# A change to a kernel

A Trainium2 kernel in raw Bass. Each change is traced through the code before it is run; then its result is given, and at the end why.

## The inputs

From the reference program:

~~~python
kernel_name = 'mk_adaln_d1_jaxref_r4_0bc225'
~~~

The reference program's inputs, by name, type and shape:

~~~text
L0_attn_x: float32 [8, 2048, 256]
L0_attn_w_qkv: float32 [256, 1536]
L0_attn_b_qkv: float32 [1536]
L0_attn_w_fc: float32 [512, 256]
L0_attn_b_fc: float32 [256]
L0_attn_gamma: float32 [256]
L0_attn_beta: float32 [256]
L0_ffn_W_r: float32 [256, 256]
L0_ffn_W_k: float32 [256, 256]
L0_ffn_W_v: float32 [256, 256]
L0_ffn_mu_r: float32 [256]
L0_ffn_mu_k: float32 [256]
L0_c: float32 [8, 256]
L0_wmod: float32 [256, 1536]
~~~

## The kernel

This version passes the check below. Parts that the changes do not touch are left out, as marked.

~~~python
from contextlib import ExitStack
import concourse.bass as bass
from concourse import mybir
F32 = mybir.dt.float32
ALU = mybir.AluOpType
ACT = mybir.ActivationFunctionType
AX = mybir.AxisListType.X
P = 128
def adaln_block(nc, x, w_qkv, b_qkv, w_fc, b_fc, gamma, beta, w_r, w_k, w_v, mu_r, mu_k, c, wmod, out):
    B, L, D = x.shape
    HD = w_fc.shape[0]
    DX = 64
    H = HD // DX
    KD = D // P
    NP = H // 2
    CT = 512
    CH = L // CT
    NT = CT // P
    LAST = D - 1
    QK = 2 * HD
    SM_SCALE = float(DX) ** -0.5
    EPS_LN, EPS_ATT = 1e-5, 1e-6
# ... lines 23 to 25 left out
    with ExitStack() as ctx:
        def sb(name, shape):
            return ctx.enter_context(nc.sbuf_tensor(name, shape, F32))
        def bank(name):
            return ctx.enter_context(nc.psum_tensor(name, [P, 512], F32))
        def sem(name):
            return ctx.enter_context(nc.semaphore(name))
        gram = bank("gram")
        tr = [bank(f"tr{h}") for h in range(KD)]
        att = [bank(f"att{q}") for q in range(2)]
        work = [bank(f"work{w}") for w in range(3)]
        ident = sb("ident", [P, P])
# ... lines 38 to 55 left out
        scratch = nc.dram_tensor("row_scratch", [B, 4 * D + QK + D], F32)
# ... lines 57 to 84 left out
        sq_junk = ctx.enter_context(nc.sbuf_tensor("sq_junk", [P, NT, D], mybir.dt.bfloat16))
# ... lines 86 to 103 left out
        NR = 5 * D + QK
# ... lines 105 to 130 left out
        w_copied = sem("w_copied")
        row8_stored = sem("row8_stored")
        rows_loaded = sem("rows_loaded")
        edge_loaded = sem("edge_loaded")
        now_ready = sem("now_ready")
        prep_step = sem("prep_step")
        qk_ready = sem("qk_ready")
        wv_step = sem("wv_step")
        wv_ready = sem("wv_ready")
        gram_done = sem("gram_done")
        g_up_ready = sem("g_up_ready")
        gram_turned = sem("gram_turned")
        g_ready = sem("g_ready")
        gq_done = sem("gq_done")
        gq_ready = sem("gq_ready")
        score_done = sem("score_done")
        sm_step = sem("sm_step")
        s_dif_ready = sem("s_dif_ready")
        exp_done = sem("exp_done")
        attn_ready = sem("attn_ready")
        pv_done = sem("pv_done")
        pv_ready = sem("pv_ready")
        m_done = sem("m_done")
        m_ready = sem("m_ready")
        x_loaded = [sem(f"x_loaded{j}") for j in range(CH)]
        st_a_done = sem("st_a_done")
        ag_a_step = sem("ag_a_step")
        rs_a_ready = sem("rs_a_ready")
        z_ready = sem("z_ready")
        z_turned = sem("z_turned")
        z_t_ready = sem("z_t_ready")
        xb_ready = sem("xb_ready")
        att_done = sem("att_done")
        ssq_ready = sem("ssq_ready")
        ve_o_done = sem("ve_o_done")
        rs_o_ready = sem("rs_o_ready")
        t_done = sem("t_done")
        x2_ready = sem("x2_ready")
        st_2_done = sem("st_2_done")
        ag_2_step = sem("ag_2_step")
# ... lines 171 to 174 left out
        h2_ready = sem("h2_ready")
        dif_done = sem("dif_done")
        xk_ready = sem("xk_ready")
        xr_ready = sem("xr_ready")
# ... lines 179 to 187 left out
        def wait_past(eng, semaphore, count):
            if not isinstance(count, int) or count > 0:
                eng.wait_ge(semaphore, count)
        block = ctx.enter_context(nc.Block())
        @block.sync
        def _(sp):
            def load_x(b, j):
                sp.dma_start(x_in[:, j], x_v[b, j]).then_inc(x_loaded[j], 16)
            def load_rows(b):
                src = scratch[b, 0:4 * D].partition_broadcast(P)
                sp.dma_start(rows[:].rearrange("p r d -> p (r d)"), src).then_inc(rows_loaded, 16)
                sp.dma_start(wqk_aug[P - 1:P, KD - 1, :], scratch[b, 4 * D:4 * D + QK].unsqueeze(0)).then_inc(edge_loaded, 16)
                sp.dma_start(res[P - 1:P, KD - 1, :], scratch[b, 4 * D + QK:5 * D + QK].unsqueeze(0)).then_inc(edge_loaded, 16)
            def next_x(b, j):
                sp.wait_ge(z_ready, CH * (b - 1) + j + 1)
                sp.wait_ge(xb_ready, CH * (b - 1) + j + 1)
                load_x(b, j)
            def next_rows(b):
                sp.wait_ge(xb_ready, CH * b)
                sp.wait_ge(now_ready, b)
                sp.wait_ge(m_ready, b)
                load_rows(b)
            def store_y(b, j):
                sp.wait_ge(y_ready, CH * b + j + 1)
                sp.dma_start(out_v[b, j], y[:, j % 2]).then_inc(y_stored[j % 2], 16)
            def row_steps(b):
                next_rows(b + 1)
                next_x(b + 2, 0)
                next_x(b + 2, 1)
                store_y(b, 0)
                next_x(b + 2, 2)
                next_x(b + 2, 3)
                for j in range(1, CH):
                    store_y(b, j)
            sp.dma_start(c_sb, c).then_inc(c_loaded, 16)
            sp.dma_start(wmod_sb, wmod.rearrange("(k p) n -> p k n", p=P)).then_inc(wmod_loaded, 16)
            for j in range(CH):
                load_x(0, j)
            sp.dma_start(w_ffn[:, 0], w_r.rearrange("(k p) n -> p k n", p=P)).then_inc(ffn_loaded, 16)
            sp.dma_start(w_ffn[:, 1], w_k.rearrange("(k p) n -> p k n", p=P)).then_inc(ffn_loaded, 16)
            sp.dma_start(w_ffn[:, 2], w_v.rearrange("(k p) n -> p k n", p=P)).then_inc(ffn_loaded, 16)
            sp.wait_ge(row8_ready, 1)
            sp.dma_start(scratch[:, :], row8).then_inc(row8_stored, 16)
            sp.wait_ge(row8_stored, 16)
            load_rows(0)
            for j in range(CH):
                next_x(1, j)
            row_steps(0)
            with sp.Fori(1, B - 2) as b:
                row_steps(b)
            next_rows(B - 1)
            for b in (B - 2, B - 1):
                for j in range(CH):
                    store_y(b, j)
            for s in range(2):
                sp.wait_ge(y_stored[s], 16 * B * CH // 2)
        @block.gpsimd
        def _(pool):
            def build_constants():
                nc.gpsimd.memset(ident[:], 0.0).then_inc(pool_step, 1)
                nc.gpsimd.memset(ident_c[:], -1.0 / D).then_inc(pool_step, 1)
                nc.gpsimd.memset(last_c[:], -1.0 / D).then_inc(pool_step, 1)
                pool.wait_ge(pool_step, 3)
                nc.gpsimd.affine_select(out=ident[:], in_=ident[:], compare_op=ALU.not_equal, fill=1.0, base=0,
                                        pattern=[[-1, P]], channel_multiplier=1).then_inc(ident_ready, 1)
# ... lines 253 to 264 left out
            def layernorm_factors(i, st, ag, st_done, ag_step, ready, eps):
# ... lines 266 to 274 left out
                nc.gpsimd.tensor_tensor(ag[:, 4], ag[:, 4], quarter[:], ALU.mult).then_inc(ag_step, 1)
                pool.wait_ge(ag_step, 4 * i + 3)
                nc.gpsimd.tensor_tensor(ag[:, 6], ag[:, 4], ag[:, 5], ALU.add).then_inc(ag_step, 1)
                pool.wait_ge(ag_step, 4 * i + 4)
                nc.gpsimd.tensor_tensor(ag[:, 7], ag[:, 6], neg_half[:], ALU.pow).then_inc(ready, 1)
            def rstd_a(b, j):
                layernorm_factors(CH * b + j, st_a[:, j], ag_a[:, j], st_a_done, ag_a_step, rs_a_ready, EPS_LN)
            def rstd_2(b, j):
                i, ag = CH * b + j, ag_2[:, j % 2]
                layernorm_factors(i, st_2[:, j % 2], ag, st_2_done, ag_2_step, rs_2_step, EPS_LN)
                nc.gpsimd.tensor_tensor(ag[:, 0], ag[:, 3], minus_one[:], ALU.mult).then_inc(rs_2_step, 1)
                pool.wait_ge(rs_2_step, 2 * i + 2)
                nc.gpsimd.tensor_tensor(ag[:, 1], ag[:, 0], ag[:, 7], ALU.mult).then_inc(rs_2_ready, 1)
            def rstd_o(b, j):
                i, s = CH * b + j, j % 2
                pool.wait_ge(ssq_ready, i + 1)
                nc.gpsimd.tensor_tensor(ve_o[:, s], ssq[:, s], eps_att[:], ALU.add).then_inc(ve_o_done, 1)
                pool.wait_ge(ve_o_done, i + 1)
                nc.gpsimd.tensor_tensor(rs_o[:, s], ve_o[:, s], neg_half[:], ALU.pow).then_inc(rs_o_ready, 1)
            def make_xb(b, j, first=False):
                pool.wait_ge(x_loaded[j], 16 * (b + 1))
                pool.wait_ge(rows_loaded, 16 * (b + 1))
                if not first:
                    pool.wait_ge(x2_ready, CH * (b - 1) + j + 1)
                nc.gpsimd.tensor_tensor(xb[:, j], x_in[:, j], rows[:, 2].unsqueeze(1).to_broadcast([P, NT, D]),
                                        ALU.add).then_inc(xb_ready, 1)
            def prep_wv(b):
                pool.wait_ge(rows_loaded, 16 * (b + 1))
                wait_past(pool, m_ready, b)
                nc.gpsimd.tensor_tensor(wv_mod[:], wv_t[:], rows[:, 0].unsqueeze(1).to_broadcast([P, NP, D]),
                                        ALU.mult).then_inc(wv_step, 1)
                pool.wait_ge(wv_step, b + 1)
                nc.gpsimd.tensor_tensor(wv_aug[:, :, 0:LAST], wv_mod[:, :, 0:LAST],
                                        wv_mod[:, :, LAST:D].to_broadcast([P, NP, LAST]), ALU.subtract)
                nc.gpsimd.tensor_copy(wv_aug[:, :, LAST], vb_col[:, :, b]).then_inc(wv_ready, 1)
            def add_y(b, j):
                i, s = CH * b + j, j % 2
                pool.wait_ge(ro_ready, 2 * i + 2)
                nc.gpsimd.tensor_tensor(y[:, s], y[:, s], x2[:, j], ALU.add).then_inc(y_ready, 1)
            def row_steps(b, last):
                n = b + 1
                for j in range(CH):
                    if not last and j == 0:
                        rstd_a(n, 0)
                        rstd_a(n, 1)
                    if j > 1:
                        add_y(b, j - 2)
                    rstd_o(b, j)
                    rstd_2(b, j)
                    if not last:
                        if j + 2 < CH:
                            rstd_a(n, j + 2)
                        make_xb(n, j)
                        if j == 1:
                            prep_wv(n)
                add_y(b, CH - 2)
                add_y(b, CH - 1)
            build_constants()
            for j in range(CH):
                rstd_a(0, j)
            pool.wait_ge(w_copied, 5)
            pool.wait_ge(vb_ready, 1)
            prep_wv(0)
            for j in range(CH):
                make_xb(0, j, first=True)
            row_steps(0, False)
            with pool.Fori(1, B - 1) as b:
                row_steps(b, False)
            row_steps(B - 1, True)
        @block.scalar
        def _(act):
            def load_weights():
                act.dma_start(wqkv_sb[:], w_qkv.rearrange("(k p) n -> p k n", p=P)).then_inc(wqkv_loaded, 16)
                act.dma_start(bqk8, b_qkv[0:QK].partition_broadcast(B)).then_inc(small_loaded, 16)
                act.dma_start(gamma8, gamma.partition_broadcast(B)).then_inc(small_loaded, 16)
                act.dma_start(beta8, beta.partition_broadcast(B)).then_inc(small_loaded, 16)
                act.dma_start(bfc8, b_fc.partition_broadcast(B)).then_inc(small_loaded, 16)
                act.dma_start(wqk_last[:], w_qkv[LAST, 0:QK].partition_broadcast(P)).then_inc(small_loaded, 16)
                with nc.allow_non_contiguous_dma(reason="three short vectors onto partitions"):
                    act.dma_start(bv_col[:], b_qkv[QK:3 * HD].rearrange("(n p) -> p n", p=P)).then_inc(small_loaded, 16)
                    act.dma_start(mu_col[:, 0], mu_r.rearrange("(k p) -> p k", p=P)).then_inc(small_loaded, 16)
                    act.dma_start(mu_col[:, 1], mu_k.rearrange("(k p) -> p k", p=P)).then_inc(small_loaded, 16)
                act.dma_start(wfc_c[:], w_fc.rearrange("(n p) d -> p n d", p=P)).then_inc(wfc_loaded, 16)
            def setup():
                act.wait_ge(c_turned, 1)
                nc.scalar.activation(th_c[:], work[0][:, 0:KD * B], ACT.Tanh, scale=0.5).then_inc(c_tanh, 1)
                for n, (dst, src) in enumerate([
                        (wv_t[:, 0:2], gram), (wv_t[:, 2:4], att[0]),
                        (w_ffn_t[:, 0], work[0]), (w_ffn_t[:, 1], work[1]), (w_ffn_t[:, 2], work[2])]):
                    act.wait_ge(w_turned, n + 1)
                    nc.scalar.activation(dst.rearrange("p a d -> p (a d)"), src[:], ACT.Copy).then_inc(w_copied, 1)
            def copy_z_t(b, j):
                i = CH * b + j
                for h in range(KD):
                    act.wait_ge(z_turned, 2 * i + h + 1)
                    nc.scalar.activation(z_t[:, j, h], tr[h][:], ACT.Copy).then_inc(z_t_ready, 1)
            def copy_gram(b):
                act.wait_ge(gram_done, b + 1)
                nc.scalar.activation(g_sb[:, 0], gram[:, 0:D], ACT.Copy)
                nc.scalar.activation(g_sb[:, 1, P:D], gram[:, D:D + P], ACT.Copy).then_inc(g_up_ready, 1)
            def copy_gram_low(b):
                act.wait_ge(gram_turned, b + 1)
                nc.scalar.activation(g_sb[:, 1, 0:P], gram[:, D + P:2 * D], ACT.Copy).then_inc(g_ready, 1)
            def copy_gq(b):
                for m in range(KD):
                    act.wait_ge(gq_done, 2 * b + m + 1)
                    nc.scalar.activation(gq[:, m], att[m][:], ACT.Copy).then_inc(gq_ready, 1)
            def exps(b):
                act.wait_ge(s_dif_ready, b + 1)
                nc.scalar.activation(s_exp[:], s_dif[:], ACT.Exp, scale=SM_SCALE).then_inc(exp_done, 1)
            def copy_pv(b):
                for g in range(2):
                    act.wait_ge(pv_done, 2 * b + g + 1)
                    nc.scalar.activation(pv_t[:, 2 * g:2 * g + 2].rearrange("p n d -> p (n d)"), att[g][:],
                                         ACT.Copy).then_inc(pv_ready, 1)
            def squares(b, j):
                i, s = CH * b + j, j % 2
                for t in range(NT):
                    if t % 2 == 0:
                        act.wait_ge(att_done, 2 * i + t // 2 + 1)
                    sq = nc.scalar.activation(sq_junk[:, t], att[t // 2][:, (t % 2) * D:(t % 2 + 1) * D], ACT.Square,
                                              scale=float(D) ** -0.5, accum_out=ssq[:, s, t:t + 1])
                sq.then_inc(ssq_ready, 1)
            def copy_h2(b, j):
                i = CH * b + j
                for h in range(KD):
                    act.wait_ge(z2_turned, 2 * i + h + 1)
                    nc.scalar.activation(h2t[:, h, 1 + j * CT:1 + (j + 1) * CT], tr[h][:], ACT.Identity,
                                         bias=mod_now[:, h:h + 1], scale=mod_now[:, 2 + h:3 + h]).then_inc(h2_ready, 1)
            def k_and_r(b, j):
                i = CH * b + j
                for h in range(KD):
                    act.wait_ge(k_done, 2 * i + h + 1)
                    nc.scalar.activation(k_act[:, h], work[h][:], ACT.Relu).then_inc(k_pos_ready, 1)
                act.wait_ge(k_pos_ready, 2 * i + 2)
                nc.scalar.activation(k_act[:], k_act[:], ACT.Square).then_inc(k_act_ready, 1)
                for q in range(2):
                    act.wait_ge(r_done, 2 * i + q + 1)
                    nc.scalar.activation(th_r[:, 2 * q:2 * q + 2].rearrange("p t d -> p (t d)"), work[2 - 2 * q][:],
                                         ACT.Tanh, scale=0.5).then_inc(th_ready, 1)
            def make_z2(b, j):
                i, s = CH * b + j, j % 2
                act.wait_ge(rs_2_ready, i + 1)
                for t in range(NT):
                    ins = nc.scalar.activation(z2[:, t], x2[:, j, t], ACT.Identity, bias=ag_2[:, s, 1, t:t + 1],
                                               scale=ag_2[:, s, 7, t:t + 1])
                ins.then_inc(z2_ready, 1)
            def row_steps(b, last):
                n = b + 1
                for j in range(CH):
                    squares(b, j)
                    if j:
                        copy_h2(b, j - 1)
                    if not last:
                        copy_z_t(n, j)
                        if j == CH - 1:
                            copy_gram(n)
                    if j:
                        k_and_r(b, j - 1)
                    if not last and j == CH - 1:
                        copy_gram_low(n)
                    make_z2(b, j)
                copy_h2(b, CH - 1)
                if not last:
                    copy_gq(n)
                    exps(n)
                k_and_r(b, CH - 1)
                if not last:
                    copy_pv(n)
            load_weights()
            setup()
            for j in range(CH):
                copy_z_t(0, j)
            copy_gram(0)
            copy_gram_low(0)
            copy_gq(0)
            exps(0)
            copy_pv(0)
            row_steps(0, False)
            with act.Fori(1, B - 1) as b:
                row_steps(b, False)
            row_steps(B - 1, True)
        @block.vector
        def _(dve):
            def setup():
                dve.wait_ge(c_tanh, 1)
                nc.vector.scalar_tensor_tensor(silu_u[:], th_c[:], 1.0, work[0][:, 0:KD * B], ALU.add,
                                               ALU.mult).then_inc(row8_step, 1)
                dve.wait_ge(row8_step, 1)
                nc.vector.tensor_scalar(silu[:], silu_u[:], 0.5, None, ALU.mult).then_inc(silu_ready, 1)
                dve.wait_ge(mod_done, 1)
# ... lines 466 to 473 left out
                for n, src in enumerate((work[1][0:B, 0:D], work[2][0:B, D:2 * D])):
                    size, sign = tmp8[:, 2 * n], tmp8[:, 2 * n + 1]
                    nc.vector.tensor_scalar(sign, src, -1.0, None, ALU.mult).then_inc(row8_step, 1)
                    dve.wait_ge(row8_step, steps + 1)
                    nc.vector.tensor_tensor(size, sign, src, ALU.max).then_inc(row8_step, 1)
                    dve.wait_ge(row8_step, steps + 2)
                    nc.vector.tensor_scalar(sign, src, 0.0, 2.0, ALU.is_ge, ALU.mult).then_inc(row8_step, 1)
                    nc.vector.tensor_scalar(size, size, 0.25, None, ALU.max).then_inc(row8_step, 1)
                    dve.wait_ge(row8_step, steps + 4)
                    nc.vector.scalar_tensor_tensor(size, sign, -1.0, size, ALU.add, ALU.mult).then_inc(row8_step, 1)
# ... lines 484 to 511 left out
                ins.then_inc(fc_ready, 1)
            def stats_a(b, j):
                i = CH * b + j
                dve.wait_ge(x_loaded[j], 16 * (b + 1))
                for t in range(NT):
                    ins = nc.vector.bn_stats(st_a[:, j, t], x_in[:, j, t])
                ins.then_inc(st_a_done, 1)
            def make_z(b, j, first=False):
                i = CH * b + j
                dve.wait_ge(rs_a_ready, i + 1)
                if not (first and j < 2):
                    dve.wait_ge(z_turned, 2 * (i - 2) + 2)
                for t in range(NT):
                    ins = nc.vector.tensor_scalar(z[:, j % 2, t, 0:LAST], x_in[:, j, t, 0:LAST], ag_a[:, j, 3, t:t + 1],
                                                  ag_a[:, j, 7, t:t + 1], ALU.subtract, ALU.mult)
                ins.then_inc(z_ready, 1)
            def make_x2(b, j):
                i, s = CH * b + j, j % 2
                wait_past(dve, xr_ready, i)
                dve.wait_ge(rs_o_ready, i + 1)
                for t in range(NT):
                    ins = nc.vector.scalar_tensor_tensor(t_buf[:, t], att[t // 2][:, (t % 2) * D:(t % 2 + 1) * D],
                                                         rs_o[:, s, t:t + 1], g_row[:], ALU.mult, ALU.mult)
                ins.then_inc(t_done, 1)
                dve.wait_ge(t_done, i + 1)
                dve.wait_ge(xb_ready, i + 1)
                nc.vector.tensor_tensor(x2[:, j], t_buf[:], xb[:, j], ALU.add).then_inc(x2_ready, 1)
            def stats_2(b, j):
                i, s = CH * b + j, j % 2
                dve.wait_ge(x2_ready, i + 1)
                for t in range(NT):
                    ins = nc.vector.bn_stats(st_2[:, s, t], x2[:, j, t])
                ins.then_inc(st_2_done, 1)
            def mix(b, j):
                i = CH * b + j
                dve.wait_ge(h2_ready, 2 * i + 2)
                prev = h2t[:, :, j * CT:(j + 1) * CT]
                nc.vector.tensor_tensor(dif, h2t[:, :, 1 + j * CT:1 + (j + 1) * CT], prev, ALU.subtract).then_inc(dif_done, 1)
                dve.wait_ge(dif_done, i + 1)
                for n, (dst, ready) in enumerate(((xk, xk_ready), (xr, xr_ready))):
                    for h in range(KD):
                        ins = nc.vector.scalar_tensor_tensor(dst[:, h], dif[:, h], mu_col[:, 1 - n, h:h + 1], prev[:, h],
                                                             ALU.mult, ALU.add)
                    ins.then_inc(ready, 1)
            def gate_o(b, j):
                i, s = CH * b + j, j % 2
                wait_past(dve, y_stored[s], 16 * (2 * b + j // 2))
                dve.wait_ge(th_ready, 2 * i + 2)
                for q in range(2):
                    dve.wait_ge(o_done, 2 * i + q + 1)
                    nc.vector.scalar_tensor_tensor(y[:, s, 2 * q:2 * q + 2].rearrange("p t d -> p (t d)"),
                                                   th_r[:, 2 * q:2 * q + 2].rearrange("p t d -> p (t d)"), 1.0,
                                                   work[1 + q][:], ALU.add, ALU.mult).then_inc(ro_ready, 1)
            def take_rows(b):
                nc.vector.tensor_copy(g_row[:], rows[:, 1])
                nc.vector.tensor_copy(mod_now[:], mod_col[:, 4:8, b])
                nc.vector.tensor_tensor(wvf[:], w_ffn_t[:, 2], rows[:, 3].unsqueeze(1).to_broadcast([P, KD, D]),
                                        ALU.mult).then_inc(now_ready, 1)
                dve.wait_ge(now_ready, b + 1)
            def prep_qk(b):
                dve.wait_ge(rows_loaded, 16 * (b + 1))
                nc.vector.tensor_scalar(neg_d[:], rows[:, 0, LAST:D], -1.0, None, ALU.mult).then_inc(prep_step, 1)
                nc.vector.tensor_copy(d_now[:], mod_col[:, 2:4, b]).then_inc(prep_step, 1)
                dve.wait_ge(prep_step, 4 * b + 2)
                nc.vector.tensor_scalar(wqk_l[:], wqk_last[:], neg_d[:], None, ALU.mult).then_inc(prep_step, 1)
                for k in range(KD):
                    ins = nc.vector.tensor_scalar(res_d[:, k], ident_c[:, k], d_now[:, k:k + 1], None, ALU.mult)
                ins.then_inc(prep_step, 1)
                dve.wait_ge(prep_step, 4 * b + 4)
                for k in range(KD):
                    n = P if k < KD - 1 else P - 1
                    nc.vector.scalar_tensor_tensor(wqk_aug[0:n, k], wqkv_sb[0:n, k, 0:QK], d_now[0:n, k:k + 1],
                                                   wqk_l[0:n], ALU.mult, ALU.add)
                    ins = nc.vector.scalar_tensor_tensor(res[0:n, k], last_c[0:n], neg_d[0:n], res_d[0:n, k],
                                                         ALU.mult, ALU.add)
                ins.then_inc(qk_ready, 1)
            def softmax_dif(b):
                dve.wait_ge(score_done, b + 1)
                for g in range(2):
                    lo = g * DX
                    block = gram[lo:lo + DX, :].rearrange("p (n e) -> p n e", n=NP)[:, :, lo:lo + DX]
                    nc.vector.tensor_reduce(s_max[lo:lo + DX], block, AX, ALU.max).then_inc(sm_step, 1)
                dve.wait_ge(sm_step, 4 * b + 2)
                for g in range(2):
                    lo = g * DX
                    block = gram[lo:lo + DX, :].rearrange("p (n e) -> p n e", n=NP)[:, :, lo:lo + DX]
                    ins = nc.vector.tensor_tensor(s_dif[lo:lo + DX], block,
                                                  s_max[lo:lo + DX].unsqueeze(2).to_broadcast([DX, NP, DX]), ALU.subtract)
                ins.then_inc(s_dif_ready, 1)
            def softmax_norm(b):
                dve.wait_ge(exp_done, b + 1)
                nc.vector.tensor_reduce(s_sum[:], s_exp[:], AX, ALU.add).then_inc(sm_step, 1)
                dve.wait_ge(sm_step, 4 * b + 3)
                nc.vector.reciprocal(s_inv[:], s_sum[:]).then_inc(sm_step, 1)
                dve.wait_ge(sm_step, 4 * b + 4)
                for g in range(2):
                    lo = g * DX
                    ins = nc.vector.tensor_tensor(attn[lo:lo + DX, :, lo:lo + DX], s_exp[lo:lo + DX],
                                                  s_inv[lo:lo + DX].unsqueeze(2).to_broadcast([DX, NP, DX]), ALU.mult)
                ins.then_inc(attn_ready, 1)
            def make_m(b):
                dve.wait_ge(m_done, b + 1)
                dve.wait_ge(edge_loaded, 32 * (b + 1))
                nc.vector.tensor_tensor(m_sb[:].rearrange("p k d -> p (k d)"), gram[:],
                                        res[:].rearrange("p k d -> p (k d)"), ALU.add).then_inc(m_ready, 1)
            def row_steps(b, last):
                n = b + 1
                for j in range(CH):
                    if j > 1:
                        gate_o(b, j - 2)
                    if not last:
                        if j == 0:
                            stats_a(n, 0)
                            stats_a(n, 1)
                        elif j + 1 < CH:
                            stats_a(n, j + 1)
                    if j == 0:
                        take_rows(b)
                    if not last:
                        if j == 0:
                            make_z(n, 0)
                        if j + 1 < CH and j:
                            make_z(n, j + 1)
                    if j:
                        mix(b, j - 1)
                    make_x2(b, j)
                    stats_2(b, j)
                    if not last and j == 0:
                        make_z(n, 1)
                        prep_qk(n)
                gate_o(b, CH - 2)
                mix(b, CH - 1)
                if not last:
                    softmax_dif(n)
                    softmax_norm(n)
                gate_o(b, CH - 1)
                if not last:
                    make_m(n)
            setup()
            dve.wait_ge(const_ready, 10)
            dve.wait_ge(wqkv_loaded, 16)
            dve.wait_ge(w_copied, 5)
            stats_a(0, 0)
            stats_a(0, 1)
            make_z(0, 0, first=True)
            stats_a(0, 2)
            make_z(0, 1, first=True)
            stats_a(0, 3)
            prep_qk(0)
            make_z(0, 2, first=True)
            make_z(0, 3, first=True)
            softmax_dif(0)
            softmax_norm(0)
            make_m(0)
            row_steps(0, False)
            with dve.Fori(1, B - 1) as b:
                row_steps(b, False)
            row_steps(B - 1, True)
        @block.tensor
        def _(pe):
            mm = nc.tensor.matmul
            def setup():
                pe.wait_ge(ident_ready, 1)
                pe.wait_ge(c_loaded, 16)
                for k in range(KD):
                    ins = nc.tensor.transpose(work[0][:, k * B:(k + 1) * B], c_sb[:, k * P:(k + 1) * P], ident[0:B, 0:B])
                ins.then_inc(c_turned, 1)
                pe.wait_ge(silu_ready, 1)
                pe.wait_ge(wmod_loaded, 16)
                for n in range(3):
                    for k in range(KD):
                        mm(work[n][0:B, :], silu[:, k * B:(k + 1) * B], wmod_sb[:, k, n * 512:(n + 1) * 512],
                           start=(k == 0), stop=(k == KD - 1))
                for n, m in enumerate((0, 1, 2, 3, 6, 7, 8, 9)):
                    for k in range(KD):
                        ins = mm(att[0][:, n * B:(n + 1) * B], wmod_sb[:, k, m * P:(m + 1) * P], silu[:, k * B:(k + 1) * B],
                                 start=(k == 0), stop=(k == KD - 1))
                ins.then_inc(mod_done, 1)
                pe.wait_ge(mod_col_ready, 1)
                pe.wait_ge(wqkv_loaded, 16)
                for g in range(2):
                    for k in range(KD):
                        mm(tr[g][0:B, :], mod_col[:, k, :], wqkv_sb[:, k, g * HD:(g + 1) * HD],
                           start=(k == 0), stop=(k == KD - 1))
                for p in range(NP):
                    for k in range(KD):
                        ins = mm(att[1][:, p * B:(p + 1) * B], wqkv_sb[:, k, QK + p * P:QK + (p + 1) * P], mod_col[:, k, :],
                                 start=(k == 0), stop=(k == KD - 1))
                ins.then_inc(bias_done, 1)
                for g, dst in enumerate((gram, att[0])):
                    for n in range(2):
                        p = 2 * g + n
                        for k in range(KD):
                            ins = nc.tensor.transpose(dst[:, n * D + k * P:n * D + (k + 1) * P],
                                                      wqkv_sb[:, k, QK + p * P:QK + (p + 1) * P], ident[:])
                    ins.then_inc(w_turned, 1)
                pe.wait_ge(ffn_loaded, 48)
                pe.wait_ge(row8_ready, 1)
                for n in range(3):
                    for ch in range(KD):
                        for dh in range(KD):
                            ins = nc.tensor.transpose(work[n][:, ch * D + dh * P:ch * D + (dh + 1) * P],
                                                      w_ffn[:, n, dh, ch * P:(ch + 1) * P], ident[:])
                    ins.then_inc(w_turned, 1)
            def gram_and_turn(b, j, first=False):
                i = CH * b + j
                pe.wait_ge(z_ready, i + 1)
                if j == 0 and not first:
                    pe.wait_ge(m_ready, b)
                for t in range(NT):
                    for k in range(KD):
                        ins = mm(gram[:, k * D:(k + 1) * D - k * P], z[:, j % 2, t, k * P:(k + 1) * P], z[:, j % 2, t, k * P:D],
                                 start=(j == 0 and t == 0 and k == 0), stop=(j == CH - 1 and t == NT - 1),
                                 skip_group_check=True)
                if j == CH - 1:
                    ins.then_inc(gram_done, 1)
                if first:
                    if j:
                        pe.wait_ge(z_t_ready, 2 * j)
                else:
                    wait_past(pe, h2_ready, 2 * (CH * (b - 1) + j))
                for h in range(KD):
                    for t in range(NT):
                        ins = nc.tensor.transpose(tr[h][:, t * P:(t + 1) * P], z[:, j % 2, t, h * P:(h + 1) * P], ident[:])
                    ins.then_inc(z_turned, 1)
            def attention(b, j):
                i = CH * b + j
                pe.wait_ge(m_ready, b + 1)
                pe.wait_ge(z_t_ready, 2 * i + 2)
                wait_past(pe, t_done, i)
                for q in range(2):
                    for t in (2 * q, 2 * q + 1):
                        for k in range(KD):
                            ins = mm(att[q][:, (t % 2) * D:(t % 2 + 1) * D], z_t[:, j, k, t * P:(t + 1) * P], m_sb[:, k],
                                     start=(k == 0), stop=(k == KD - 1))
                    ins.then_inc(att_done, 1)
            def turn_z2(b, j, last):
                i = CH * b + j
                pe.wait_ge(z2_ready, i + 1)
                if not last:
                    pe.wait_ge(z_t_ready, 2 * (i + CH) + 2)
                else:
                    wait_past(pe, h2_ready, 2 * i)
                for h in range(KD):
                    for t in range(NT):
                        ins = nc.tensor.transpose(tr[h][:, t * P:(t + 1) * P], z2[:, t, h * P:(h + 1) * P], ident[:])
                    ins.then_inc(z2_turned, 1)
            def ffn_in(b, j):
                i = CH * b + j
                pe.wait_ge(xk_ready, i + 1)
                wait_past(pe, th_ready, 2 * i)
                for dh in range(KD):
                    if dh == 1:
                        wait_past(pe, ro_ready, 2 * i - 1)
                    for ch in range(KD):
                        ins = mm(work[dh][:], w_ffn_t[:, 1, ch, dh * P:(dh + 1) * P], xk[:, ch], start=(ch == 0), stop=(ch == KD - 1))
                    ins.then_inc(k_done, 1)
                pe.wait_ge(xr_ready, i + 1)
                for q in range(2):
                    if q == 0:
                        wait_past(pe, ro_ready, 2 * i)
                    else:
                        pe.wait_ge(k_pos_ready, 2 * i + 1)
                    for t in (2 * q, 2 * q + 1):
                        for ch in range(KD):
                            ins = mm(work[2 - 2 * q][:, (t % 2) * D:(t % 2 + 1) * D], xr[:, ch, t * P:(t + 1) * P],
                                     w_ffn_t[:, 0, ch], start=(ch == 0), stop=(ch == KD - 1))
                    ins.then_inc(r_done, 1)
            def ffn_out(b, j):
                i = CH * b + j
                pe.wait_ge(now_ready, b + 1)
                pe.wait_ge(k_act_ready, i + 1)
                for q in range(2):
                    if q == 1:
                        pe.wait_ge(th_ready, 2 * i + 1)
                    for t in (2 * q, 2 * q + 1):
                        for ch in range(KD):
                            ins = mm(work[1 + q][:, (t % 2) * D:(t % 2 + 1) * D], k_act[:, ch, t * P:(t + 1) * P], wvf[:, ch],
                                     start=(ch == 0), stop=(ch == KD - 1))
                    ins.then_inc(o_done, 1)
            def turn_gram(b):
                pe.wait_ge(g_up_ready, b + 1)
                nc.tensor.transpose(gram[:, D + P:2 * D], g_sb[:, 0, P:D], ident[:]).then_inc(gram_turned, 1)
            def gram_q(b):
                pe.wait_ge(g_ready, b + 1)
                pe.wait_ge(qk_ready, b + 1)
                pe.wait_ge(edge_loaded, 32 * (b + 1))
                wait_past(pe, t_done, CH * b)
                for m in range(KD):
                    for k in range(KD):
                        ins = mm(att[m][:], g_sb[:, k, m * P:(m + 1) * P], wqk_aug[:, k, 0:HD], start=(k == 0), stop=(k == KD - 1))
                    ins.then_inc(gq_done, 1)
            def scores(b):
                pe.wait_ge(gq_ready, 2 * b + 2)
                for p in range(NP):
                    for m in range(KD):
                        ins = mm(gram[:, p * P:(p + 1) * P], gq[:, m, p * P:(p + 1) * P], wqk_aug[:, m, HD + p * P:HD + (p + 1) * P],
                                 start=(m == 0), stop=(m == KD - 1))
                ins.then_inc(score_done, 1)
            def wv_attn(b):
                pe.wait_ge(attn_ready, b + 1)
                pe.wait_ge(wv_ready, b + 1)
                for p in range(NP):
                    ins = mm(att[p // 2][:, (p % 2) * D:(p % 2 + 1) * D], attn[:, p], wv_aug[:, p], start=True, stop=True)
                    if p % 2:
                        ins.then_inc(pv_done, 1)
            def make_m(b):
                pe.wait_ge(pv_ready, 2 * b + 2)
                for k in range(KD):
                    for p in range(NP):
                        ins = mm(gram[:, k * D:(k + 1) * D], pv_t[:, p, k * P:(k + 1) * P], wfc_c[:, p], start=(p == 0), stop=(p == NP - 1))
                ins.then_inc(m_done, 1)
            def row_steps(b, last):
                n = b + 1
                for j in range(CH):
                    attention(b, j)
                    if j:
                        turn_z2(b, j - 1, last)
                    if not last:
                        gram_and_turn(n, j)
                    if j:
                        ffn_in(b, j - 1)
                    if not last and j == CH - 1:
                        turn_gram(n)
                    if j:
                        ffn_out(b, j - 1)
                turn_z2(b, CH - 1, last)
                if not last:
                    gram_q(n)
                    scores(n)
                ffn_in(b, CH - 1)
                if not last:
                    wv_attn(n)
                ffn_out(b, CH - 1)
                if not last:
                    make_m(n)
            setup()
            pe.wait_ge(w_copied, 5)
            for j in range(CH):
                gram_and_turn(0, j, first=True)
            turn_gram(0)
            gram_q(0)
            scores(0)
            wv_attn(0)
            pe.wait_ge(fc_ready, 1)
            make_m(0)
            row_steps(0, False)
            with pe.Fori(1, B - 1) as b:
                row_steps(b, False)
            row_steps(B - 1, True)
_INS = ['L0_attn_x', 'L0_attn_w_qkv', 'L0_attn_b_qkv', 'L0_attn_w_fc', 'L0_attn_b_fc', 'L0_attn_gamma', 'L0_attn_beta',
        'L0_ffn_W_r', 'L0_ffn_W_k', 'L0_ffn_W_v', 'L0_ffn_mu_r', 'L0_ffn_mu_k', 'L0_c', 'L0_wmod']
def kernel(**inputs):
# ... lines 865 to 870 left out
    for name in _INS:
        a = _np.ascontiguousarray(inputs[name])
        arrays[f"in_{name}_dram"] = a
        args.append(nc.dram_tensor(f"in_{name}_dram", a.shape, _mybir.dt.from_np(a.dtype), kind="ExternalInput").ap())
    shape = arrays["in_L0_attn_x_dram"].shape
    args.append(nc.dram_tensor("out_0_dram", shape, _mybir.dt.float32, kind="ExternalOutput").ap())
# ... lines 877 to 880 left out
~~~

## The check

Each version is built for the chip and then run in the instruction-level simulator with its race detector on. The run must end, and the outputs must be finite and agree with the reference within bounds. A version can fail by a data race, a semaphore race, a deadlock, NaN or inf, wrong values, a read of memory that it has not written, or a refusal by the build. The simulator fills memory that was never written with NaN and refuses most reads of bytes that still belong to an earlier tile.

## Change 1, to the kernel above

~~~diff
--- before.py
+++ after.py
@@ -137,7 +137,6 @@
         qk_ready = sem("qk_ready")
         wv_step = sem("wv_step")
         wv_ready = sem("wv_ready")
-        gram_done = sem("gram_done")
         g_up_ready = sem("g_up_ready")
         gram_turned = sem("gram_turned")
         g_ready = sem("g_ready")
@@ -158,6 +157,7 @@
         rs_a_ready = sem("rs_a_ready")
         z_ready = sem("z_ready")
         z_turned = sem("z_turned")
+        z_used = sem("z_used")
         z_t_ready = sem("z_t_ready")
         xb_ready = sem("xb_ready")
         att_done = sem("att_done")
@@ -214,8 +214,8 @@
                 next_rows(b + 1)
                 next_x(b + 2, 0)
                 next_x(b + 2, 1)
+                next_x(b + 2, 2)
                 store_y(b, 0)
-                next_x(b + 2, 2)
                 next_x(b + 2, 3)
                 for j in range(1, CH):
                     store_y(b, j)
@@ -311,24 +311,36 @@
                 i, s = CH * b + j, j % 2
                 pool.wait_ge(ro_ready, 2 * i + 2)
                 nc.gpsimd.tensor_tensor(y[:, s], y[:, s], x2[:, j], ALU.add).then_inc(y_ready, 1)
-            def row_steps(b, last):
+            def row_steps(b, near, far):
                 n = b + 1
-                for j in range(CH):
-                    if not last and j == 0:
-                        rstd_a(n, 0)
-                        rstd_a(n, 1)
-                    if j > 1:
-                        add_y(b, j - 2)
-                    rstd_o(b, j)
-                    rstd_2(b, j)
-                    if not last:
-                        if j + 2 < CH:
-                            rstd_a(n, j + 2)
-                        make_xb(n, j)
-                        if j == 1:
-                            prep_wv(n)
-                add_y(b, CH - 2)
-                add_y(b, CH - 1)
+                rstd_o(b, 0)
+                rstd_2(b, 0)
+                rstd_o(b, 1)
+                if near:
+                    make_xb(n, 0)
+                rstd_2(b, 1)
+                rstd_o(b, 2)
+                if near:
+                    make_xb(n, 1)
+                rstd_2(b, 2)
+                if near:
+                    make_xb(n, 2)
+                add_y(b, 0)
+                rstd_o(b, 3)
+                rstd_2(b, 3)
+                if near:
+                    make_xb(n, 3)
+                if far:
+                    rstd_a(n + 1, 0)
+                    rstd_a(n + 1, 1)
+                if near:
+                    prep_wv(n)
+                add_y(b, 1)
+                if far:
+                    rstd_a(n + 1, 2)
+                    rstd_a(n + 1, 3)
+                add_y(b, 2)
+                add_y(b, 3)
             build_constants()
             for j in range(CH):
                 rstd_a(0, j)
@@ -337,10 +349,13 @@
             prep_wv(0)
             for j in range(CH):
                 make_xb(0, j, first=True)
-            row_steps(0, False)
-            with pool.Fori(1, B - 1) as b:
-                row_steps(b, False)
-            row_steps(B - 1, True)
+            for j in range(CH):
+                rstd_a(1, j)
+            row_steps(0, True, True)
+            with pool.Fori(1, B - 2) as b:
+                row_steps(b, True, True)
+            row_steps(B - 2, True, False)
+            row_steps(B - 1, False, False)
         @block.scalar
         def _(act):
             def load_weights():
@@ -369,7 +384,7 @@
                     act.wait_ge(z_turned, 2 * i + h + 1)
                     nc.scalar.activation(z_t[:, j, h], tr[h][:], ACT.Copy).then_inc(z_t_ready, 1)
             def copy_gram(b):
-                act.wait_ge(gram_done, b + 1)
+                act.wait_ge(z_used, CH * (b + 1))
                 nc.scalar.activation(g_sb[:, 0], gram[:, 0:D], ACT.Copy)
                 nc.scalar.activation(g_sb[:, 1, P:D], gram[:, D:D + P], ACT.Copy).then_inc(g_up_ready, 1)
             def copy_gram_low(b):
@@ -419,28 +434,31 @@
                     ins = nc.scalar.activation(z2[:, t], x2[:, j, t], ACT.Identity, bias=ag_2[:, s, 1, t:t + 1],
                                                scale=ag_2[:, s, 7, t:t + 1])
                 ins.then_inc(z2_ready, 1)
-            def row_steps(b, last):
+            def row_steps(b, near):
                 n = b + 1
                 for j in range(CH):
                     squares(b, j)
+                    if near:
+                        copy_z_t(n, j)
+                    if j:
+                        make_z2(b, j - 1)
+                    if near and j == CH - 1:
+                        copy_gram(n)
+                    if j > 1:
+                        k_and_r(b, j - 2)
+                    if near and j == CH - 1:
+                        copy_gram_low(n)
                     if j:
                         copy_h2(b, j - 1)
-                    if not last:
-                        copy_z_t(n, j)
-                        if j == CH - 1:
-                            copy_gram(n)
-                    if j:
-                        k_and_r(b, j - 1)
-                    if not last and j == CH - 1:
-                        copy_gram_low(n)
-                    make_z2(b, j)
+                make_z2(b, CH - 1)
+                if near:
+                    copy_gq(n)
+                k_and_r(b, CH - 2)
                 copy_h2(b, CH - 1)
-                if not last:
-                    copy_gq(n)
+                if near:
                     exps(n)
+                    copy_pv(n)
                 k_and_r(b, CH - 1)
-                if not last:
-                    copy_pv(n)
             load_weights()
             setup()
             for j in range(CH):
@@ -450,10 +468,10 @@
             copy_gq(0)
             exps(0)
             copy_pv(0)
-            row_steps(0, False)
+            row_steps(0, True)
             with act.Fori(1, B - 1) as b:
-                row_steps(b, False)
-            row_steps(B - 1, True)
+                row_steps(b, True)
+            row_steps(B - 1, False)
         @block.vector
         def _(dve):
             def setup():
@@ -520,7 +538,7 @@
                 i = CH * b + j
                 dve.wait_ge(rs_a_ready, i + 1)
                 if not (first and j < 2):
-                    dve.wait_ge(z_turned, 2 * (i - 2) + 2)
+                    dve.wait_ge(z_used, i - 1)
                 for t in range(NT):
                     ins = nc.vector.tensor_scalar(z[:, j % 2, t, 0:LAST], x_in[:, j, t, 0:LAST], ag_a[:, j, 3, t:t + 1],
                                                   ag_a[:, j, 7, t:t + 1], ALU.subtract, ALU.mult)
@@ -614,39 +632,44 @@
                 dve.wait_ge(edge_loaded, 32 * (b + 1))
                 nc.vector.tensor_tensor(m_sb[:].rearrange("p k d -> p (k d)"), gram[:],
                                         res[:].rearrange("p k d -> p (k d)"), ALU.add).then_inc(m_ready, 1)
-            def row_steps(b, last):
+            def row_steps(b, near, far):
                 n = b + 1
-                for j in range(CH):
-                    if j > 1:
-                        gate_o(b, j - 2)
-                    if not last:
-                        if j == 0:
-                            stats_a(n, 0)
-                            stats_a(n, 1)
-                        elif j + 1 < CH:
-                            stats_a(n, j + 1)
-                    if j == 0:
-                        take_rows(b)
-                    if not last:
-                        if j == 0:
-                            make_z(n, 0)
-                        if j + 1 < CH and j:
-                            make_z(n, j + 1)
-                    if j:
-                        mix(b, j - 1)
-                    make_x2(b, j)
-                    stats_2(b, j)
-                    if not last and j == 0:
-                        make_z(n, 1)
-                        prep_qk(n)
-                gate_o(b, CH - 2)
-                mix(b, CH - 1)
-                if not last:
+                take_rows(b)
+                make_x2(b, 0)
+                stats_2(b, 0)
+                if near:
+                    make_z(n, 2)
+                make_x2(b, 1)
+                stats_2(b, 1)
+                mix(b, 0)
+                if near:
+                    make_z(n, 3)
+                make_x2(b, 2)
+                stats_2(b, 2)
+                if near:
+                    prep_qk(n)
+                mix(b, 1)
+                gate_o(b, 0)
+                make_x2(b, 3)
+                stats_2(b, 3)
+                if far:
+                    for j in range(2):
+                        stats_a(n + 1, j)
+                    for j in range(2):
+                        make_z(n + 1, j)
+                mix(b, 2)
+                gate_o(b, 1)
+                if far:
+                    for j in range(2, CH):
+                        stats_a(n + 1, j)
+                if near:
                     softmax_dif(n)
                     softmax_norm(n)
-                gate_o(b, CH - 1)
-                if not last:
+                mix(b, 3)
+                gate_o(b, 2)
+                if near:
                     make_m(n)
+                gate_o(b, 3)
             setup()
             dve.wait_ge(const_ready, 10)
             dve.wait_ge(wqkv_loaded, 16)
@@ -663,10 +686,15 @@
             softmax_dif(0)
             softmax_norm(0)
             make_m(0)
-            row_steps(0, False)
-            with dve.Fori(1, B - 1) as b:
-                row_steps(b, False)
-            row_steps(B - 1, True)
+            for j in range(CH):
+                stats_a(1, j)
+            make_z(1, 0)
+            make_z(1, 1)
+            row_steps(0, True, True)
+            with dve.Fori(1, B - 2) as b:
+                row_steps(b, True, True)
+            row_steps(B - 2, True, False)
+            row_steps(B - 1, False, False)
         @block.tensor
         def _(pe):
             mm = nc.tensor.matmul
@@ -713,9 +741,19 @@
                             ins = nc.tensor.transpose(work[n][:, ch * D + dh * P:ch * D + (dh + 1) * P],
                                                       w_ffn[:, n, dh, ch * P:(ch + 1) * P], ident[:])
                     ins.then_inc(w_turned, 1)
-            def gram_and_turn(b, j, first=False):
+            def turn_and_gram(b, j, first=False):
                 i = CH * b + j
                 pe.wait_ge(z_ready, i + 1)
+                if first or j == 1:
+                    wait_past(pe, z_t_ready, 2 * i)
+                elif j == 0:
+                    wait_past(pe, h2_ready, 2 * CH * (b - 1))
+                else:
+                    pe.wait_ge(h2_ready, 2 * (CH * (b - 1) + j - 1))
+                for h in range(KD):
+                    for t in range(NT):
+                        ins = nc.tensor.transpose(tr[h][:, t * P:(t + 1) * P], z[:, j % 2, t, h * P:(h + 1) * P], ident[:])
+                    ins.then_inc(z_turned, 1)
                 if j == 0 and not first:
                     pe.wait_ge(m_ready, b)
                 for t in range(NT):
@@ -723,17 +761,7 @@
                         ins = mm(gram[:, k * D:(k + 1) * D - k * P], z[:, j % 2, t, k * P:(k + 1) * P], z[:, j % 2, t, k * P:D],
                                  start=(j == 0 and t == 0 and k == 0), stop=(j == CH - 1 and t == NT - 1),
                                  skip_group_check=True)
-                if j == CH - 1:
-                    ins.then_inc(gram_done, 1)
-                if first:
-                    if j:
-                        pe.wait_ge(z_t_ready, 2 * j)
-                else:
-                    wait_past(pe, h2_ready, 2 * (CH * (b - 1) + j))
-                for h in range(KD):
-                    for t in range(NT):
-                        ins = nc.tensor.transpose(tr[h][:, t * P:(t + 1) * P], z[:, j % 2, t, h * P:(h + 1) * P], ident[:])
-                    ins.then_inc(z_turned, 1)
+                ins.then_inc(z_used, 1)
             def attention(b, j):
                 i = CH * b + j
                 pe.wait_ge(m_ready, b + 1)
@@ -748,8 +776,8 @@
             def turn_z2(b, j, last):
                 i = CH * b + j
                 pe.wait_ge(z2_ready, i + 1)
-                if not last:
-                    pe.wait_ge(z_t_ready, 2 * (i + CH) + 2)
+                if not last and j < CH - 1:
+                    pe.wait_ge(z_t_ready, 2 * (i + 1 + CH) + 2)
                 else:
                     wait_past(pe, h2_ready, 2 * i)
                 for h in range(KD):
@@ -825,30 +853,33 @@
                 n = b + 1
                 for j in range(CH):
                     attention(b, j)
-                    if j:
-                        turn_z2(b, j - 1, last)
                     if not last:
-                        gram_and_turn(n, j)
-                    if j:
-                        ffn_in(b, j - 1)
+                        turn_and_gram(n, j)
+                    if j > 1:
+                        ffn_in(b, j - 2)
                     if not last and j == CH - 1:
                         turn_gram(n)
                     if j:
-                        ffn_out(b, j - 1)
-                turn_z2(b, CH - 1, last)
+                        turn_z2(b, j - 1, last)
+                    if j > 1:
+                        ffn_out(b, j - 2)
                 if not last:
                     gram_q(n)
+                ffn_in(b, CH - 2)
+                if not last:
                     scores(n)
+                turn_z2(b, CH - 1, last)
+                ffn_out(b, CH - 2)
+                if not last:
+                    wv_attn(n)
                 ffn_in(b, CH - 1)
                 if not last:
-                    wv_attn(n)
+                    make_m(n)
                 ffn_out(b, CH - 1)
-                if not last:
-                    make_m(n)
             setup()
             pe.wait_ge(w_copied, 5)
             for j in range(CH):
-                gram_and_turn(0, j, first=True)
+                turn_and_gram(0, j, first=True)
             turn_gram(0)
             gram_q(0)
             scores(0)
~~~

### Trace

1. The hunks, in order.
- Semaphores: `gram_done` is removed and `z_used` is added, so the count is unchanged.
- SP: `next_x(b + 2, 2)` moves ahead of `store_y(b, 0)`.
- Pool: `row_steps(b, near, far)` is unrolled. `rstd_a(n + 1, ·)` runs a row earlier, `prep_wv(n)` comes after `make_xb(n, 3)`, and the add_y calls move. A prologue adds `rstd_a(1, j)`, and the loop becomes 1..B-3 plus two peeled rows.
- ACT: `copy_gram` waits on `z_used`. make_z2 and k_and_r are delayed by a step, and copy_h2, copy_gq, exps and copy_pv are reordered.
- DVE: `make_z` waits `z_used >= i - 1`. `row_steps` is unrolled with new places for make_z, stats_a, mix and gate_o, and the prologue and peeling match the Pool's.
- PE: `turn_and_gram` transposes first and then accumulates, with new waits on tr. `turn_z2` has a new wait, and the ffn_in, ffn_out, scores, wv_attn and make_m order changes.

2. Semaphore rename. `ins.then_inc(z_used, 1)` fires once per tile, on the last matmul of tile i. `copy_gram(b)` waits `CH * (b + 1)`, which is 4 for row 0: all four tiles. No printed line still names `gram_done`. This agrees.

3. z slots. make_z of tile i overwrites slot i%2, last used by tile i-2, and needs `z_used >= i - 1`. For i=2 that is 1, meaning tile 0 is finished. For i=4 it is 3, meaning tile 2 is finished. The transposes of tile i precede its matmuls on PE, and the Trainium skill's TensorE page says matmuls complete in program order (a transpose being a matmul in transpose mode). Closed by `dve.wait_ge(z_used, i - 1)`.

4. tr banks, row b with n=b+1.
- tg(n,0) waits `h2_ready >= 2*CH*b`, so copy_h2(b-1,3) is done.
- tg(n,1) waits `z_t_ready >= 2*i`, so the copy of tile (n,0) is done.
- turn_z2(b,0) waits 2*(i+1+CH)+2, so z_t(n,1) is copied.
- tg(n,2) waits 2*(CH*b+1), so h2(b,0) is copied. tg(n,3) waits for h2(b,1) in the same way.
- turn_z2(b,3) takes the else branch, `h2_ready >= 2*i`, so h2(b,2) is copied.
- For n=1, j=0 the count is 0 and no wait is issued. The last reader is copy_z_t(0,3). It precedes copy_gram(0) on ACT, whose `g_up_ready` PE awaits in turn_gram(0).

The banks are covered.

5. gram, att and work. tg(n,0) still waits `m_ready >= n` before its matmuls. gram_q(n) waits `t_done` at CH*n, scores waits `gq_ready`, and make_m waits `pv_ready`. On the work banks, ffn_in and ffn_out still alternate tile by tile. No bank is left uncovered by the new order.

6. x_in, ag_a and st_a a row early. Does stats_a(n+1, j) meet its data? SP loads x(b+2, j) after `z_ready` and `xb_ready` for (b+1, j). Those come from make_z(n, j) and make_xb(n, j), both placed earlier in row b or in the row before. st_a[:, j] was read before make_z(n, j) could pass `rs_a_ready`. The prologue stats_a(1, j) uses `next_x(1, j)`, which SP issues before `row_steps(0)`. The inner waits of layernorm_factors are partly left out and are not judged.

7. z2 and ag_2 on ACT. make_z2(b,1) at j=2 follows copy_h2(b,0) at the end of j=1, which waited for `z2_turned`, so the single z2 buffer is free. ag_2 slot j%2 is rewritten by rstd_2(b, j) after `ssq_ready` of (b, j). squares(b, j) follows make_z2(b, j-2) on ACT, whose queue the skill's PSUM page calls strict FIFO. This closes.

8. Row constants. take_rows(b) now opens the DVE row, after gate_o(b-1, 3), which waited `o_done`, so wvf is free. mod_now is free because mix(b-1, 3) waited `h2_ready`. rows(b) was awaited by prep_qk(b) a row earlier. No fault.

9. DVE waits against the new order. The moved calls carry waits of their own. `make_x2` has no hunk and still says:
`wait_past(dve, xr_ready, i)` with `i = CH * b + j`.
So make_x2(b, j) needs xr_ready at CH*b+j. The printed increment of xr_ready is in `mix`: `for n, (dst, ready) in enumerate(((xk, xk_ready), (xr, xr_ready)))` followed by `ins.then_inc(ready, 1)`, one per mix call. Hence make_x2(b, j) requires mix(b, j-1) to have finished.

In the old order this held, since `if j: mix(b, j - 1)` stood directly before `make_x2(b, j)`.

10. Does the new order keep it? Row 0 on DVE runs take_rows(0), make_x2(0,0), stats_2(0,0), make_z(1,2), make_x2(0,1), stats_2(0,1), mix(0,0).
- make_x2(0,0): i=0, an int, so wait_past issues nothing and it passes.
- make_x2(0,1): i=1, so the DVE waits for xr_ready >= 1. No mix has run, so the count is 0. The instruction that would raise it, mix(0,0), stands three calls later on the same queue.

Could another engine raise xr_ready? On PE it is only waited on, in ffn_in (`pe.wait_ge(xr_ready, i + 1)`). Pool, ACT and SP do not name it in printed lines. The left-out lines of setup are unseen, but ffn_in's count of i+1 fits one increment per mix and no extra one. The skill's PSUM page states that the VectorE queue is strict FIFO, so mix(0,0) cannot overtake the wait.

11. Are later waits also affected? make_x2(0,2) needs 2 while only mix(0,0) precedes it. make_x2(0,3) needs 3 while only mix(0,0) and mix(0,1) precede it. The same holds in every row, middle and last included, so the stop does not depend on schedule.

12. What else then stops. Without x2(0,1), Pool halts at rstd_2(0,1) or make_xb(1,1). ACT never gets `rs_2_ready` for tile 1, and PE halts at attention(0,2) on `t_done`. No engine can release the DVE.

13. Weighing. The z, tr, z2 and row-constant changes close on their waits. The stale count in make_x2 is met in row 0, tile 1, on every schedule, and no race, NaN or space fault was found ahead of it. The forecast is a hang: DVE waiting on its own later instruction.

Verdict before the run: it deadlocks (chance of passing: 3 in 100).

### Result

The version deadlocked.

~~~text
DeadlockException: Deadlock detected!
simulate(): machine quiescent with 61 timeline(s) still parked — deadlock:
  core 0 I-1147: parked on SemWait { wait: SyncWait { sync_type: semaphore, id: 156, ant_name: Some("att_done"), wait_mode: sem_ge_imm, wait_value: Some(5), wait_reg: None }, receive_overhead_ns: 8 }
  core 0 I-1748: parked on SemWait { wait: SyncWait { sync_type: semaphore, id: 171, ant_name: Some("xr_ready"), wait_mode: sem_ge_imm, wait_value: Some(1), wait_reg: None }, receive_overhead_ns: 11 }
[cut]
~~~

## Trying a fix

Steps 9 to 11 found this: I-1748 is parked on xr_ready at 1, the wait in make_x2(0, 1), ahead of mix(0, 0). The list is cut; att_done at 5 is squares(0, 2). The repair must count only mixes already queued: CH * b plus 0, 0, 1, 2.

~~~diff
--- before.py
+++ after.py
@@ -546,5 +546,5 @@
             def make_x2(b, j):
                 i, s = CH * b + j, j % 2
-                wait_past(dve, xr_ready, i)
+                wait_past(dve, xr_ready, CH * b + max(j - 1, 0))
                 dve.wait_ge(rs_o_ready, i + 1)
                 for t in range(NT):
~~~

Each make_x2 now waits exactly for the last mix queued before it, so dif, which likely shares t_buf, is still fully read before the overwrite. In the other direction, stats_2 waits for x2_ready before the next mix writes. Recounting a whole row finds every other wait fed by work queued earlier. The remaining risk is a left-out alias, or a late race that this deadlock hid; a pass is likely. Chance of passing: 87 in 100.

The patched version passed the check.

The run confirms that the machine no longer stops and that outputs, races and semaphores are clean in the simulator; the patched version was not run on a chip. The patch cures the fault and gives up no part of the change: each `make_x2` still waits for the last `mix` queued before it, and no order is added. That `dif` shares `t_buf` is a guess at left-out lines, which the pass does not settle.

## Why change 1 failed

The rule, from the code and the strict FIFO of the VectorE queue (step 10): a wait cannot be met by an increment queued behind it on the same engine. Before the change, `if j: mix(b, j - 1)` stood ahead of `make_x2(b, j)`, so the count `i` was always reachable. A chip would likely hang too (not run).

The trace in hindsight. The forecast was right, and steps 9 to 11 decided it. In step 10 "three calls later" is a miscount: only `stats_2(0,1)` stands between, so `mix(0,0)` is two calls after `make_x2(0,1)`, which does not change the verdict.
Step 12, "or make_xb(1,1)", is false: `rstd_2(0,1)` and `rstd_o(0,2)` precede it on Pool, and the latter needs `ssq_ready` 3, which the parked `squares(0,2)` does not give. The same step names `rs_2_ready` for ACT; ACT is parked earlier, at `squares(0,2)`.
Step 12's halt at `rstd_2(0,1)` rests on left-out lines of `layernorm_factors`. Step 10 left unseen `setup` lines open, and the result settles that none raised `xr_ready` to 1. The passing run of the patched version bears out steps 3 to 8 in the simulator: no second fault stood behind the deadlock.

To carry over. When calls on one in-order queue are reordered, recount each wait in the moved helpers. Where that same queue raises the semaphore, count only the increments issued before the wait; where another engine raises it, check that the increment does not itself depend on work queued behind the wait.
